# A change to a kernel

A Trainium2 kernel in raw Bass. Each change is traced through the code before it is run; then its result is given, and at the end why.

## The inputs

From the reference program:

~~~python
kernel_name = 'mk_perceiver_d1_seqx_r2_de0d68'
~~~

The reference program's inputs, by name, type and shape:

~~~text
x: float32 [8, 128, 512]
ctx_1024: float32 [8, 2048, 512]
L0_xattn_Wq: float32 [512, 512]
L0_xattn_bq: float32 [512]
L0_xattn_Wk: float32 [512, 512]
L0_xattn_bk: float32 [512]
L0_xattn_Wv: float32 [512, 512]
L0_xattn_bv: float32 [512]
L0_xattn_Wo: float32 [512, 512]
L0_xattn_bo: float32 [512]
L0_attn_w_in: float32 [512, 2048]
L0_attn_b_in: float32 [2048]
L0_attn_w_conv: float32 [4, 1024]
L0_attn_b_conv: float32 [1024]
L0_attn_w_x: float32 [1024, 96]
L0_attn_w_dt: float32 [64, 1024]
L0_attn_A_log: float32 [1024, 16]
L0_attn_D: float32 [1024]
L0_attn_w_out: float32 [1024, 512]
L0_ffn_dw_kernel: float32 [512, 1, 3]
L0_ffn_dw_bias: float32 [512]
L0_ffn_pw_w: float32 [512, 512]
L0_ffn_pw_b: float32 [512]
L0_ffn_router_w: float32 [8, 512]
L0_ffn_router_b: float32 [8]
L0_ffn_expert_w: float32 [8, 512, 512]
L0_ffn_expert_b: float32 [8, 512]
L0_ffn_out_w: float32 [512, 512]
L0_ffn_out_b: float32 [512]
L0_ffn_norm_w: float32 [512]
L0_ffn_ff_down_w: float32 [128, 512]
L0_ffn_ff_down_b: float32 [128]
L0_ffn_ff_up_w: float32 [512, 128]
L0_ffn_ff_up_b: float32 [512]
~~~

## The kernel

This version passes the check below. Parts that the changes do not touch are left out, as marked.

~~~python
from contextlib import ExitStack
from dataclasses import dataclass
import concourse.bass as bass
from concourse import mybir
F32 = mybir.dt.float32
F32R = mybir.dt.float32r
U32 = mybir.dt.uint32
ALU = mybir.AluOpType
ACT = mybir.ActivationFunctionType
AX = mybir.AxisListType
P = 128
BANK = 512
B, L, D = 8, 128, 512
KC = D // P
T = B * L
SKV = 2048
H, DH = 16, 32
HG = P // DH
# ... lines 19 to 23 left out
class Stage:
    def __init__(self, nc, ctx, prefix):
        self.nc, self.ctx, self.prefix = nc, ctx, prefix
    def sb(self, name, shape, dt=F32):
        return self.ctx.enter_context(self.nc.sbuf_tensor(f"{self.prefix}_{name}", shape, dt))
    def ps(self, name, shape):
        return self.ctx.enter_context(self.nc.psum_tensor(f"{self.prefix}_{name}", shape, F32))
    def sems(self, *names):
        return [self.ctx.enter_context(self.nc.semaphore(f"{self.prefix}_{n}")) for n in names]
@dataclass
class Mixing:
    SIGNALS = ("o_made", "added", "chain", "var_ready", "root_ready", "scaled", "normed", "turned", "hi_out", "lo_out",
               "biased", "wi_hi_out", "wi_lo_out", "a_stored")
# ... lines 37 to 57 left out
    a_stored: object
    def quarter(self, n):
        return slice(self.ORDER[n] * BANK, (self.ORDER[n] + 1) * BANK)
def layer_norm_steps(eng, x, out, stats, mv, rstd, root_ready, var_ready, chain, done, b, base):
# ... lines 62 to 65 left out
    eng.tensor_scalar(rstd, mv[:, 1:2], EPS, None, ALU.add).then_inc(var_ready, 1)
# ... lines 67 to 70 left out
def queries(nc, x, wq_t, bq, ident_dram, ident, xt, to_split, q_scratch, q_stored):
    with ExitStack() as ctx:
        st = Stage(nc, ctx, "q")
# ... lines 74 to 85 left out
        (w_in, chain, var_ready, root_ready, scaled, normed, turned, hi_out, lo_out, split_hi, wq_lo_out, q_made,
         q_out) = st.sems("w_in", "chain", "var_ready", "root_ready", "scaled", "normed", "turned", "hi_out", "lo_out",
                          "split_hi", "wq_lo_out", "q_made", "q_out")
        x_in = st.sems("x_in0", "x_in1")
        whole_in = st.sems(*[f"whole_in{n}" for n in range(len(to_split))])
# ... lines 91 to 94 left out
        def _(sp):
            def load_whole(n):
                sp.dma_start(whole[:, n], to_split[n][0]).then_inc(whole_in[n], 16)
            for half in range(2):
                bs = slice(B // 2 * half, B // 2 * (half + 1))
                sp.dma_start(xt[:, bs], x[bs].rearrange("b l d -> l b d")).then_inc(x_in[half], 16)
                if half == 0:
                    sp.dma_start(ident[:], ident_dram).then_inc(x_in[0], 16)
# ... lines 103 to 112 left out
        def _(act):
# ... lines 114 to 122 left out
            def normalise(b):
# ... lines 124 to 126 left out
                nc.scalar.activation(xn[:, b % 2], xt[:, b, :], ACT.Identity, bias=shift_by[:, b:b + 1],
                                     scale=rstd[:, b:b + 1]).then_inc(normed, 1)
# ... lines 129 to 152 left out
        def _(dve):
            def statistics(b):
# ... lines 155 to 160 left out
                dve.tensor_scalar(rstd[:, b:b + 1], mv[:, b, 1:2], EPS, None, ALU.add).then_inc(var_ready, 1)
# ... lines 162 to 171 left out
            def empty(n):
                bs, m = tile_of(n)
                dve.wait_ge(q_made, n + 1)
                dve.tensor_scalar(q_t[:, bs, m, :], qp[:, n % 4, :].rearrange("p (b l) -> p b l", l=L),
                                  bias[:, m:m + 1], float(DH) ** -0.5, ALU.add, ALU.mult).then_inc(q_out, 1)
# ... lines 177 to 188 left out
        def _(pe):
            pe.wait_ge(x_in[0], 32)
            def project(n):
# ... lines 192 to 195 left out
                for k in range(KC):
                    if n == 0:
                        pe.wait_ge(wq_lo_out, k + 1)
                    x_hi, x_lo = (part[:, k, g * BANK:(g + 1) * BANK] for part in (xn_hi, xn_lo))
# ... lines 200 to 203 left out
            for b in range(B):
# ... lines 205 to 207 left out
                for k in range(KC):
                    mm = pe.transpose(tp[:, b % 2, k * L:(k + 1) * L], xn[:, b % 2, k * P:(k + 1) * P], ident[:])
# ... lines 210 to 218 left out
def attention(nc, ctx_t, w_hi, w_lo, c_hi, c_lo, bk, bv, ident, q_scratch, q_stored, kv_scratch, a_scratch, mix):
    with ExitStack() as ctx:
        st = Stage(nc, ctx, "a")
        wk_hi, wk_lo, wv_hi, wv_lo = w_hi[:, 0], w_lo[:, 0], w_hi[:, 1], w_lo[:, 1]
        xres, wo, xn_hi, xn_lo, ln = mix.xres, mix.wo, mix.xn_hi, mix.xn_lo, mix
        raw = st.sb("raw", [P, KC, BANK])
        k_new = st.sb("k_new", [P, 2, BANK])
        v_new = st.sb("v_new", [P, 2, D])
        v = st.sb("v", [P, 2, SKV // P, P])
        stack = st.sb("stack", [P, RING, BANK])
# ... lines 229 to 241 stand in the diff
        rstd, shift_by = st.sb("rstd", [P, B]), st.sb("shift_by", [P, B])
        xn = k_new
        at = v_new[:].rearrange("p s (k l) -> p s k l", k=KC)
        ones = st.sb("ones", [P, L])
        bias_k = st.sb("bias_k", [P, KC])
        bias_v = st.sb("bias_v", [P, D])
        inv_t = st.sb("inv_t", [P, L])
        s_ps = st.ps("s", [P, CH, BANK])
# ... lines 250 to 260 stand in the diff
        stack_in = st.sems(*[f"stack_in{s}" for s in range(RING)])
        q_in = st.sems(*[f"q_in{m}" for m in range(KC)])
        v_in = st.sems("v_in0", "v_in1")
        at_in = st.sems("at_in0", "at_in1")
        block = ctx.enter_context(nc.Block())
        AHEAD = 2
        GROUPS = H // HG
        quarter = lambda r: slice(DH * r, DH * r + DH)
# ... lines 269 to 272 left out
        LAST = H * (B - 1)
        half_no = lambda h, s: LAST + 2 * h + s
# ... lines 275 to 281 left out
        def _(sp):
            sp.dma_start(bias_k[:], bk).then_inc(small_in, 16)
            sp.dma_start(bias_v[:], bv.partition_broadcast(P)).then_inc(small_in, 16)
            def load_raw(b, c, k):
                sp.dma_start(raw[:, k], ctx_t[b, c, :, k]).then_inc(raw_in[k], 16)
            def load_queries(b, m):
                for r in range(HG):
                    sp.dma_start(q_stack[quarter(r), HG * m:HG * m + HG, :],
                                 q_scratch[b, m].rearrange("(p d) l -> d p l", d=DH)).then_inc(q_in[m], 16)
# ... lines 291 to 296 left out
            def store_keys(b, c, p):
                sp.wait_ge(k_out, H * b + HG * c + p + 1)
                sp.dma_start(kv_scratch[b, 0, p, :, cols_of(c)], k_new[:, p % 2]).then_inc(k_stored[p % 2], 16)
            def store_values(b, c, p):
                sp.wait_ge(v_out, H * b + HG * c + p + 1)
                sp.dma_start(kv_scratch[b, 1, :, :, (KV * c + p) * P:(KV * c + p + 1) * P].rearrange("g p n -> p g n"),
                             v_new[:, p % 2].rearrange("p (g n) -> p g n", n=P)).then_inc(v_stored[p % 2], 16)
            def refill_raw(b, c, k):
                sp.wait_ge(clo_out, KC * (CH * b + c - AHEAD) + k + 1)
# ... lines 306 to 321 left out
            def slot(b, g, p, projects, final):
                h = HG * g + p
                if h < H - RING:
                    sp.wait_ge(scored, H * b + h + 1 if projects or h == 0 else half_no(h, 1))
                    sp.wait_ge(k_stored[(g + 1) % 2], 16 * 2 * CH * (b + 1))
                    load_stack(b, h + RING)
                if p == 1:
                    if g >= 2:
                        sp.wait_ge(weighed, CH * (GROUPS * b + g - 1))
# ... lines 331 to 333 left out
                if projects:
                    if p == HG - 1:
                        sp.wait_ge(scored, H * b + h + 1)
                        load_queries(b + 1, g)
                    store_keys(b + 1, g, p)
                    if h >= H - RING:
                        sp.wait_ge(scored, H * b + h + 1)
# ... lines 341 to 345 left out
            def store_out(b, g):
                sp.wait_ge(out_ready, GROUPS * b + g + 1)
                sp.dma_start(a_scratch[b, :, g, :], out_t[:, g % 2, :]).then_inc(ln.a_stored, 16)
# ... lines 349 to 360 left out
            def load_mixer_weights(n):
                for k in range(KC):
                    if n:
                        sp.wait_ge(ln.wi_lo_out, KC * (n - 1) + k + 1)
                    else:
                        sp.wait_ge(clo_out, KC * (CH * (B - 1) + CH - 1 - AHEAD) + k + 1)
                    sp.dma_start(raw[:, k], mix.w_in[:, k, mix.quarter(n)]).then_inc(raw_in[k], 16)
            def load_outputs(j):
                if j >= 2:
                    sp.wait_ge(ln.o_made, j - 1)
                sp.wait_ge(ln.a_stored, 16 * GROUPS * (j + 1))
                sp.dma_start(at[:, j % 2], a_scratch[j]).then_inc(at_in[j % 2], 16)
            sp.dma_start(wo[:], mix.wo_t).then_inc(small_in, 16)
            sp.dma_start(bo_all[:], mix.bo.partition_broadcast(P)).then_inc(small_in, 16)
# ... lines 375 to 390 left out
        def _(pool):
            nc.gpsimd.memset(ones[:], 1.0).then_inc(ones_out, 1)
            def split_rest(b, c, k):
                pool.wait_ge(chi_out, KC * (CH * b + c - AHEAD) + k + 1)
                s = (c + CH) % 2
                nc.gpsimd.tensor_tensor(c_lo[:, s, k], raw[:, k], c_hi[:, s, k].bitcast(F32),
                                        ALU.subtract).then_inc(clo_out, 1)
            def add_weights(b, g, p, fresh):
                n, w = H * b + HG * g + p, pt_head(g, p)
                pool.wait_ge(exped, n + 1)
                if not (fresh and g == 0 and p == 0):
                    pool.wait_ge(quartered, n)
                nc.gpsimd.tensor_tensor(half[:], w[:, 0:2], w[:, 2:4], ALU.add).then_inc(halved, 1)
                pool.wait_ge(halved, n + 1)
                if not (fresh and g == 0 and p == 0):
                    pool.wait_ge(parted, n)
                nc.gpsimd.tensor_tensor(fourth[:], half[:, 0], half[:, 1], ALU.add).then_inc(quartered, 1)
# ... lines 408 to 414 stand in the diff
            for k in range(KC):
                split_rest(1, 0, k)
            def heads(b, fresh, projects, final):
                for g in range(GROUPS):
                    for p in range(HG):
                        add_weights(b, g, p, fresh)
# ... lines 421 to 430 left out
            def add_output_bias(j):
                nc.gpsimd.tensor_tensor(xres[:, j, :], xres[:, j, :], bo_all[:], ALU.add).then_inc(ln.biased, 1)
            pool.wait_ge(small_in, 64)
            for h in range(H):
# ... lines 435 to 442 left out
        def _(act):
            act.wait_ge(small_in, 32)
            def split_head(b, c, k):
                act.wait_ge(projected, 2 * CH * (CH * b + c - 1))
                act.wait_ge(raw_in[k], 16 * (CH * b + c - AHEAD + 1))
                nc.scalar.copy(c_hi[:, (c + CH) % 2, k], raw[:, k]).then_inc(chi_out, 1)
            def bias_keys(b, c, p, src, fresh=False):
                if not (fresh and c == 0 and p < 2):
                    act.wait_ge(k_stored[p % 2], 16 * (2 * CH * b + 2 * c + p // 2))
                act.wait_ge(projected, 2 * H * b + tile_no(c, p, 0) + 1)
                nc.scalar.activation(k_new[:, p % 2], src, ACT.Identity, bias=bias_k[:, p:p + 1]).then_inc(k_out, 1)
            def exponentials(b, g, p, fresh, halves=False):
                act.wait_ge(shifted, half_no(HG * g + p, 1) if halves else H * b + HG * g + p + 1)
                if not (fresh and g == 0):
# ... lines 457 to 473 stand in the diff
            for c in range(CH):
                for p in range(HG):
                    t = tile_no(c, p, 0)
                    bias_keys(0, c, p, s_ps[:, t % CH, :], True)
# ... lines 478 to 493 stand in the diff
            with act.Fori(1, B - 2) as b:
                heads(b, False, True, False)
            heads(B - 2, False, True, True)
            def round_mixer_weights(n, k):
                act.wait_ge(projected, 2 * H * B)
# ... lines 499 to 503 left out
            def normalise(j):
# ... lines 505 to 509 left out
                nc.scalar.activation(xn[:, j % 2], xres[:, j, :], ACT.Identity, bias=shift_by[:, j:j + 1],
                                     scale=rstd[:, j:j + 1]).then_inc(ln.normed, 1)
            def round_turned(j):
                act.wait_ge(ln.turned, j + 1)
                nc.scalar.copy(xn_hi[:, j], p_ps[:, 1].rearrange("p (k l) -> p k l", k=KC)).then_inc(ln.hi_out, 1)
# ... lines 515 to 521 left out
                if batch_at(h, 5) is not None:
                    normalise(batch_at(h, 5))
                if batch_at(h, 7) is not None:
                    round_turned(batch_at(h, 7))
# ... lines 526 to 532 stand in the diff
                mixer_rows(h)
        @block.vector
        def _(dve):
            dve.wait_ge(small_in, 32)
            def bias_values(b, c, p, src, fresh=False):
                if not (fresh and c == 0 and p < 2):
                    dve.wait_ge(v_stored[p % 2], 16 * (2 * CH * b + 2 * c + p // 2))
                dve.wait_ge(projected, 2 * H * b + tile_no(c, p, 1) + 1)
                dve.tensor_tensor(v_new[:, p % 2], src, bias_v[:], ALU.add).then_inc(v_out, 1)
            def top_of_blocks(n, fresh=False):
                dve.wait_ge(scored, n + 1)
                if not fresh:
                    dve.wait_ge(top_turned, n)
                dve.tensor_reduce(top[:], s_ps[:].rearrange("p i n -> p (i n)").rearrange("p (k q) -> p q k", q=L),
                                  AX.X, ALU.max).then_inc(blocked, 1)
# ... lines 548 to 554 stand in the diff
                if not fresh:
                    dve.wait_ge(exped, n)
                dve.tensor_tensor(shift[:].rearrange("p (k q) -> p k q", q=L),
                                  s_ps[:].rearrange("p i n -> p (i n)").rearrange("p (k q) -> p k q", q=L),
                                  neg_rows[:].unsqueeze(1).to_broadcast([P, SKV // P, L]), ALU.add).then_inc(shifted, 1)
            def top_of_half(h, s):
                dve.wait_ge(scored, half_no(h, s))
                dve.wait_ge(top_turned, half_no(h - 1, s) if h >= 2 else LAST + 1)
                dve.tensor_reduce((top_late if s else top)[:], place_of(s).rearrange("p i n -> p (i n)")
# ... lines 564 to 570 stand in the diff
                dve.wait_ge(exped, LAST + h)
                dve.tensor_tensor(shift[:, in_half(s)].rearrange("p (k q) -> p k q", q=L),
                                  place_of(s).rearrange("p i n -> p (i n)").rearrange("p (k q) -> p k q", q=L),
                                  neg_rows[:].unsqueeze(1).to_broadcast([P, HALF * KV, L]), ALU.add)\
                   .then_inc(shifted, 1)
            def finish_group(b, g, stored):
                dve.wait_ge(totaled, GROUPS * b + g + 1)
                dve.reciprocal(inv_t[:], o_ps[:, L:2 * L]).then_inc(inv_out, 1)
                dve.wait_ge(inv_out, GROUPS * b + g + 1)
                if stored:
                    dve.wait_ge(ln.a_stored, 16 * (GROUPS * b + g - 1))
                dve.tensor_tensor(out_t[:, g % 2, :], o_ps[:, :L], inv_t[:], ALU.mult).then_inc(out_ready, 1)
# ... lines 583 to 588 left out
            def slot(b, g, p, first):
                n = H * b + HG * g + p + 1
# ... lines 591 to 597 left out
                bias_values(b + 1, g, p, p_ps[:, 1])
# ... lines 599 to 605 left out
            def add_output(j):
                dve.wait_ge(ln.o_made, j + 1)
                dve.wait_ge(ln.biased, j + 1)
                dve.tensor_tensor(xres[:, j, :], xres[:, j, :], p_ps[:, 0], ALU.add).then_inc(ln.added, 1)
# ... lines 610 to 612 left out
            def variance(j):
# ... lines 614 to 616 left out
                dve.tensor_scalar(rstd[:, j:j + 1], mv[:, j, 1:2], EPS, None, ALU.add).then_inc(ln.var_ready, 1)
# ... lines 618 to 623 left out
            def rest_of_turned(j):
                dve.wait_ge(ln.hi_out, j + 1)
                dve.tensor_tensor(xn_lo[:, j], p_ps[:, 1].rearrange("p (k l) -> p k l", k=KC),
# ... lines 627 to 636 left out
            for h in range(1, H):
# ... lines 638 to 647 left out
            mixer_rows(H)
            mixer_rows(H + 1)
            finish_group(B - 1, GROUPS - 1, True)
            for h in heads_and_after[H + 1:]:
                mixer_rows(h)
        @block.tensor
        def _(pe):
# ... lines 655 to 658 left out
            def split_done(b, c):
                pe.wait_ge(clo_out, KC * (CH * b + c - AHEAD + 1))
            def keys(b, c, p, out, ks):
                part_of = slice(p * P, (p + 1) * P)
                for k in ks:
                    mm = three(out, wk_hi[:, k, part_of], wk_lo[:, k, part_of], c_hi[:, c % 2, k, :], c_lo[:, c % 2, k, :],
                               k == 0, k == KC - 1)
                if ks[-1] == KC - 1:
                    mm.then_inc(projected, 1)
            def values(b, c, p, out):
# ... lines 669 to 672 left out
                mm.then_inc(projected, 1)
            for c in range(CH):
                if c >= AHEAD:
                    split_done(0, c)
                for p in range(HG):
                    t = tile_no(c, p, 0)
                    if t >= CH:
                        pe.wait_ge(k_out, t // 2 - 1)
                    keys(0, c, p, s_ps[:, t % CH, :], range(KC))
                    if t >= CH:
                        pe.wait_ge(v_out, t // 2 - 1)
                    values(0, c, p, s_ps[:, (t + 1) % CH, :])
            def scores(b, h):
                pe.wait_ge(stack_in[h % RING], 64 * (H // RING * b + h // RING + 1))
                pe.wait_ge(q_in[h // HG], 64 * (b + 1))
                for j in range(KV):
                    for r in range(CH):
                        mm = pe.matmul(s_ps[:, r, j * P:(j + 1) * P], stack[quarter(r), h % RING, j * P:(j + 1) * P],
                                       q_stack[quarter(r), h, :], start=True, stop=True, tile_position=(DH * r, 0))
                mm.then_inc(scored, 1)
            def half_scores(h, s):
                pe.wait_ge(stack_in[h % RING], 64 * (H // RING * (B - 1) + h // RING + 1))
                pe.wait_ge(q_in[h // HG], 64 * B)
                pe.wait_ge(shifted, half_no(h - 1, s) if h >= 2 else LAST + 1)
                for j in range(KV):
                    for i in range(HALF):
                        r = HALF * s + i
                        mm = pe.matmul(place_of(s)[:, i, j * P:(j + 1) * P], stack[quarter(r), h % RING, j * P:(j + 1) * P],
                                       q_stack[quarter(r), h, :], start=True, stop=True, tile_position=(DH * r, 0))
                mm.then_inc(scored, 1)
            def turn_half(h, s):
# ... lines 704 to 723 stand in the diff
                    pe.wait_ge(v_in[g % 2], 16 * (GROUPS // 2 * b + g // 2 + 1))
                    if not (fresh and g == 0):
                        pe.wait_ge(out_ready, GROUPS * b + g)
                for j in range(KV):
                    for q in range(HG):
                        mm = pe.matmul(o_ps[DH * q:DH * q + DH, :L], v[:, g % 2, KV * i + j, DH * q:DH * q + DH],
                                       pt_chunk(g, q, i)[:, j * L:(j + 1) * L], start=(i == 0 and j == 0),
                                       stop=(i == CH - 1 and j == KV - 1), tile_position=(0, DH * q))
# ... lines 732 to 741 stand in the diff
            pe.wait_ge(k_out, H)
# ... lines 743 to 749 stand in the diff
                elif not first:
                    weigh(b - 1, GROUPS - 1, p, False)
            def slot(b, g, p, first):
                h = HG * g + p
                n = H * b + h + 1
                pe.wait_ge(shifted, n)
                if h + 1 < H:
                    scores(b, h + 1)
                else:
                    scores(b + 1, 0)
                weigh_last(b, g, p, first)
                if p == 0:
                    split_done(b + 1, g)
# ... lines 763 to 770 stand in the diff
                for g in range(GROUPS):
                    for p in range(HG):
                        slot(b, g, p, first)
            heads(0, True)
            with pe.Fori(1, B - 1) as b:
                heads(b, False)
            def project_output(h, lag, ks):
                j = batch_at(h, lag)
                if j is not None:
                    if ks[0] == 0:
                        pe.wait_ge(small_in, 64)
# ... lines 782 to 784 left out
                        else:
                            pe.wait_ge(k_out, H * B)
                    for k in ks:
                        mm = pe.matmul(p_ps[:, 0], at[:, j % 2, k], wo[:, k, :], start=(k == 0), stop=(k == KC - 1))
                    if ks[-1] == KC - 1:
                        mm.then_inc(ln.o_made, 1)
            def turn_normalised(h):
                j = batch_at(h, 7)
                if j is not None:
# ... lines 794 to 796 left out
                    else:
                        pe.wait_ge(v_out, H * B)
                    for k in range(KC):
                        mm = pe.transpose(p_ps[:, 1, k * L:(k + 1) * L], xn[:, j % 2, k * P:(k + 1) * P], ident[:])
                    mm.then_inc(ln.turned, 1)
            weigh_last(B - 1, 0, 0, False)
            for h in range(1, H):
                for s in range(2):
                    half_scores(h, s)
                turn_half(h, 0)
                turn_normalised(h)
# ... lines 808 to 814 stand in the diff
            for i in range(CH):
                weigh(B - 1, GROUPS - 1, i, False)
                if i == 1:
                    turn_normalised(H + 1)
            for h in heads_and_after[H + 1:]:
# ... lines 820 to 824 left out
G, BG = 2, B // 2
def mixer_in(nc, a_scratch, mix, wi_hi, wi_lo, b_in, w_conv, b_conv, w_x, ident, to_load, bc_scratch, rows, u, gate, xd):
    with ExitStack() as ctx:
        st = Stage(nc, ctx, "m")
        xres, wo, xn_hi, xn_lo, ln = mix.xres, mix.wo, mix.xn_hi, mix.xn_lo, mix
        J = B - 1
        at = st.sb("at", [P, KC, L])
# ... lines 832 to 846 left out
        (w_in_s, i_made, i_out, taps, conv_done, u_done, padded, xd_made, xd_out, a_in) = st.sems(
            "w_in", "i_made", "i_out", "taps", "conv_done", "u_done", "padded", "xd_made", "xd_out", "a_in")
        wi_in = st.sems("wi_in0", "wi_in1")
        block = ctx.enter_context(nc.Block())
        ORDER = [c for q in mix.ORDER for c in range(KC * q, KC * q + KC)]
        tiles = [(c, g) for g in range(G) for c in ORDER[:KC]] + [(c, g) for c in ORDER[KC:] for g in range(G)]
        number = {tile: n for n, tile in enumerate(tiles)}
        @block.sync
        def _(sp):
            for dst, src in ((bi, b_in), (wc, w_conv), (bc, b_conv), (wx, w_x)) + to_load:
                sp.dma_start(dst[:], src).then_inc(w_in_s, 16)
            sp.wait_ge(ln.a_stored, 16 * KC * B)
            sp.dma_start(at[:], a_scratch[J]).then_inc(a_in, 16)
            for s in range(2):
                sp.dma_start(wi_raw[:, s], mix.w_in[:, :, mix.quarter(2 + s)]).then_inc(wi_in[s], 16)
            sp.wait_ge(xd_out, G)
            sp.dma_start(bc_scratch, xd[DTR:XD, :]).then_inc(a_in, 16)
# ... lines 864 to 869 stand in the diff
                nc.gpsimd.tensor_tensor(wi_lo[:, s], wi_raw[:, s], wi_hi[:, s].bitcast(F32), ALU.subtract)\
                    .then_inc(ln.wi_lo_out, 1)
        @block.scalar
        def _(act):
            def round_w(s):
                act.wait_ge(wi_in[s], 16)
                act.wait_ge(i_made, G * KC * (s + 1))
# ... lines 877 to 887 left out
                    nc.scalar.activation(gate[:, c - DT, g * BANK:(g + 1) * BANK], ip[:, n % 4, :], ACT.Silu,
                                         bias=bi[:, c:c + 1]).then_inc(i_out, 1)
            def make_u(c):
                act.wait_ge(conv_done, c + 1)
# ... lines 892 to 898 stand in the diff
            take_projected(1)
            act.wait_ge(ln.scaled, J + 1)
            nc.scalar.activation(xn[:], xres[:, J, :], ACT.Identity, bias=shift_by[:], scale=rstd[:]).then_inc(ln.normed, 1)
            take_projected(2)
            take_projected(3)
# ... lines 904 to 909 stand in the diff
                c, g = tiles[n]
                if g == G - 1 and 1 <= c < DT:
                    make_u(c - 1)
                if n == number[DT + KC, G - 1]:
                    make_u(DT - 1)
        @block.vector
        def _(dve):
            dve.wait_ge(ln.o_made, J + 1)
            dve.wait_ge(ln.biased, J + 1)
            dve.tensor_tensor(xres[:, J, :], xres[:, J, :], op[:, 0, :], ALU.add).then_inc(ln.added, 1)
# ... lines 920 to 924 left out
            dve.tensor_scalar(rstd[:], mv[:, 1:2], EPS, None, ALU.add).then_inc(ln.var_ready, 1)
# ... lines 926 to 933 left out
            for c in range(DT):
                dve.wait_ge(i_out, number[c, G - 1] + 1)
# ... lines 936 to 940 left out
                for k in range(TW - 1):
                    dve.wait_ge(taps, 3 * c + k + 1)
                    dve.scalar_tensor_tensor(out=acc[:, s], in0=xc[:, s, :, k:k + L], scalar=wc[:, c, k:k + 1],
                                             in1=acc[:, s], op0=ALU.mult, op1=ALU.add)\
                       .then_inc(conv_done if k == TW - 2 else taps, 1)
            for g in range(G):
# ... lines 947 to 949 left out
        def _(pe):
            def x_dbl():
                pe.wait_ge(w_in_s, 112)
                pe.wait_ge(u_done, DT)
                for g in range(G):
# ... lines 955 to 958 left out
            def project(n):
# ... lines 960 to 962 left out
                quarter = n // (G * KC)
# ... lines 964 to 974 left out
            for k in range(KC):
                mm = pe.matmul(op[:, 0, :], at[:, k, :], wo[:, k, :], start=(k == 0), stop=(k == KC - 1))
# ... lines 977 to 980 left out
            for k in range(KC):
                mm = pe.transpose(tp[:, k * L:(k + 1) * L], xn[:, k * P:(k + 1) * P], ident[:])
            mm.then_inc(ln.turned, 1)
            pe.wait_ge(ln.lo_out, B)
            for n in range(KC, len(tiles)):
                project(n)
                if n == number[2 * DT - 2, G - 1]:
                    x_dbl()
def mixer_scan(nc, wd, a_neg, dsk, ident, bc_scratch, w_out, rows, places, u, gate, xd):
    with ExitStack() as ctx:
        st = Stage(nc, ctx, "s")
        PAIRS = N // 2
        TILES = G * DT
# ... lines 994 to 1008 left out
        (w_out_in, early_diag, a_ready, zeroed, d_made, soft_out, delta_out, du_out, du_turned, du_t_out, xd_turned,
         b_turned_out, diag_out, even_decayed, odd_decayed, even_driven, odd_driven, even_scanned, odd_scanned,
         even_weighed, odd_weighed, summed, skipped) = st.sems(
# ... lines 1012 to 1014 left out
        row_in = st.sems(*[f"row_in{n}" for n in range(N // 4)])
# ... lines 1016 to 1031 left out
        def _(sp):
            for g in range(G):
# ... lines 1034 to 1047 left out
        def _(pool):
# ... lines 1049 to 1051 left out
            def add_delta(t):
                pool.wait_ge(soft_out, log_no(t))
                nc.gpsimd.tensor_tensor(delta[:, t % 3], delta[:, t % 3], relu[:, t % 2], ALU.add).then_inc(delta_out, 1)
# ... lines 1055 to 1086 left out
        def _(act):
# ... lines 1088 to 1097 left out
            def exp_delta(t):
                act.wait_ge(soft_out, abs_no(t))
                nc.scalar.activation(delta[:, t % 3], delta[:, t % 3], ACT.Exp, scale=-1.0).then_inc(soft_out, 1)
# ... lines 1101 to 1108 left out
            def make_diagonal(k, g):
                if g:
                    act.wait_ge(odd_driven, PAIRS * (DT - 1) + k + 1)
                for b in range(BG):
                    nc.scalar.activation(diag[:, k, b], ident[:], ACT.Copy,
                                         scale=b_turned[:, BG * g + b, 2 * k + 1:2 * k + 2]).then_inc(diag_out, 1)
# ... lines 1115 to 1122 left out
            for t, k, q in steps:
# ... lines 1124 to 1127 left out
                nc.scalar.activation(by_batch(even_decay[:, q % 2, :])[:, :, 1:], by_batch(delta[:, t % 3, :])[:, :, 1:],
                                     ACT.Exp, scale=a_neg[:, t % DT, 2 * k:2 * k + 1]).then_inc(even_decayed, 1)
                if q >= 3:
                    act.wait_ge(odd_scanned, q - 2)
                nc.scalar.activation(by_batch(odd_decay[:, q % 3, :])[:, :, 1:], by_batch(delta[:, t % 3, :])[:, :, 1:],
                                     ACT.Exp, scale=a_neg[:, t % DT, 2 * k + 1:2 * k + 2]).then_inc(odd_decayed, 1)
# ... lines 1134 to 1148 left out
        def _(dve):
# ... lines 1150 to 1157 left out
            def first_delta(t):
                dve.wait_ge(soft_out, log_no(t))
                dve.scalar_tensor_tensor(out=delta[:, t], in0=y_ps[:, t, :], scalar=0.0, in1=delta[:, t], op0=ALU.max,
                                         op1=ALU.add).then_inc(delta_out, 1)
# ... lines 1162 to 1175 left out
            def scan_even(t, k, q):
# ... lines 1177 to 1180 left out
                dve.tensor_tensor_scan(even_state[:, q % 2, :], even_decay[:, q % 2, :], even_drive[:, q % 3], 0.0,
                                       ALU.mult, ALU.add).then_inc(even_scanned, 1)
            def scan_odd(t, k, q):
# ... lines 1184 to 1187 left out
                dve.tensor_tensor_scan(odd_state[:, q % 2], odd_decay[:, q % 3], odd_drive[:, q % 2, :], 0.0,
                                       ALU.mult, ALU.add).then_inc(odd_scanned, 1)
# ... lines 1190 to 1197 left out
            def finish(t):
                d = t % DT
                dve.wait_ge(summed, odd_sum_no(PAIRS * (t + 1) - 1))
                dve.scalar_tensor_tensor(out=y_ps[:, t % 2, :], in0=u[:, d, cols_of(t)], scalar=dsk[:, d:d + 1],
                                         in1=y_ps[:, t % 2, :], op0=ALU.mult, op1=ALU.add).then_inc(skipped, 1)
# ... lines 1203 to 1280 left out
def experts(nc, w, ident, iota, rows, x_hi, x_lo, ew_hi, ew_lo, pw, xres, u, u_place, r_scratch, out):
    with ExitStack() as ctx:
        st = Stage(nc, ctx, "e")
        ones = st.sb("ones", [P, P])
# ... lines 1285 to 1324 left out
        (ew_in, ew_hi_out, ew_lo_out, w_hi_out, wo_lo_out, u_hi_out, u_lo_out, ow_in) = st.sems(
            "ew_in", "ew_hi_out", "ew_lo_out", "w_hi_out", "wo_lo_out", "u_hi_out", "u_lo_out",
            "ow_in")
        (w_in, made, chain, rooted, turned, copied, padded, first_tap, taps, y_hi_out, lo_out, silu_out, x1_out, x1_hi_out,
         lg_out, dstep, astep, act_out, weighed, comb_lo_out, hp_out, ss_made, rows_made, added, h_out, fd_made, f_made,
         fin_out, stored) = st.sems(
# ... lines 1331 to 1333 left out
        route_in = st.sems("route_in0", "route_in1")
# ... lines 1335 to 1353 left out
        def _(sp):
# ... lines 1355 to 1364 left out
            def load_route(e):
                if e >= 2:
                    sp.wait_ge(weighed, 2 * NT * (e - 1))
# ... lines 1368 to 1385 left out
        def _(pool):
            nc.gpsimd.memset(xf_t[:, :, :, 0:K3 - 1], 0.0).then_inc(padded, 1)
            nc.gpsimd.memset(ones[:], 1.0).then_inc(padded, 1)
# ... lines 1389 to 1408 left out
            nc.gpsimd.memset(h_t, 0.0).then_inc(padded, 1)
            for e in range(2, E):
                for half in range(2):
                    rest_of_expert(e, half)
                if e == 2:
                    for b in range(B):
                        nc.gpsimd.tensor_tensor(xres[:, b, :], xres[:, b, :], fub[:], ALU.add).then_inc(padded, 1)
# ... lines 1416 to 1418 left out
        def _(act):
# ... lines 1420 to 1428 left out
            def normalise(b):
# ... lines 1430 to 1434 left out
                nc.scalar.activation(xn[:, b % 2], xres[:, b, :], ACT.Identity, bias=shift_by[:, b:b + 1],
                                     scale=rstd[:, b:b + 1]).then_inc(rooted, 1)
# ... lines 1437 to 1439 left out
            def start_convolution(n):
# ... lines 1441 to 1445 left out
                nc.scalar.activation(by_batch(conv[:, k, cols]), xf_t[:, k, BG * (n // KC):BG * (n // KC) + BG, K3 - 1:],
                                     ACT.Identity, bias=dwb[:, k:k + 1], scale=dw[:, k, K3 - 1:K3]).then_inc(first_tap, 1)
# ... lines 1448 to 1484 left out
            def silu_expert(e, n):
                i = NT * e + n
                act.wait_ge(made, expert_no(i))
                if i >= ACTS:
                    act.wait_ge(weighed, 2 * (i - ACTS + 1))
                nc.scalar.activation(act_e[:, i % ACTS], ps[:, i % 4, :], ACT.Silu, bias=eb[:, e, n % KC:n % KC + 1])\
                    .then_inc(act_out, 1)
            def round_combined(n):
                k, cols = tile_of(n)
                act.wait_ge(weighed, 2 * (UNITS - NT + n + 1))
# ... lines 1495 to 1514 left out
        def _(dve):
            def finish_convolution(n):
# ... lines 1517 to 1519 left out
                for j in range(K3 - 1):
                    if j:
                        dve.wait_ge(taps, 2 * n + j)
                    dve.scalar_tensor_tensor(out=c, in0=xf_t[:, k, BG * (n // KC):BG * (n // KC) + BG, j:j + L],
                                             scalar=dw[:, k, j:j + 1], in1=c, op0=ALU.mult, op1=ALU.add).then_inc(taps, 1)
            def statistics(b):
                dve.wait_ge(made, b + 1)
                dve.tensor_tensor(xres[:, b, :], xres[:, b, :], ps[:, b % 4, :], ALU.add).then_inc(chain, 1)
# ... lines 1528 to 1532 left out
                dve.tensor_scalar(rstd[:, b:b + 1], mv[:, b, 1:2], EPS, None, ALU.add).then_inc(chain, 1)
# ... lines 1534 to 1544 left out
            for b in range(B):
# ... lines 1546 to 1550 left out
                if b == 4:
                    dve.wait_ge(padded, PAD)
# ... lines 1553 to 1560 left out
            for n in range(NT):
# ... lines 1562 to 1564 left out
                dve.tensor_tensor(by_batch(x1_t[:, k, cols]), xf_t[:, k, BG * g:BG * g + BG, K3 - 1:], by_batch(h_t[:, k, cols]),
                                  ALU.add).then_inc(x1_out, 1)
# ... lines 1567 to 1666 left out
        def _(pe):
# ... lines 1668 to 1771 left out
            def spread(g):
# ... lines 1773 to 1811 left out
def layer(nc, a, out):
# ... lines 1813 to 1817 left out
    with ExitStack() as ctx:
        st = Stage(nc, ctx, "l")
# ... lines 1820 to 1825 left out
        ident, xres, wo = st.sb("ident", [P, P]), st.sb("xres", [P, B, D]), st.sb("wo", [P, KC, D])
# ... lines 1827 to 1889 left out
~~~

## The check

Each version is built for the chip and then run in the instruction-level simulator with its race detector on. The run must end, and the outputs must be finite and agree with the reference within bounds. A version can fail by a data race, a semaphore race, a deadlock, NaN or inf, wrong values, a read of memory that it has not written, or a refusal by the build. The simulator fills memory that was never written with NaN and refuses most reads of bytes that still belong to an earlier tile. The race detector takes semaphore waits and drains, with what follows from them, as order. Queue order serves between TensorE's matmuls and transposes, except in the row-tile case below; on another engine it does not order a compute instruction's write after an earlier compute instruction's read, whatever the distance. It also counts as data races, when nothing orders them, two engines on one PSUM bank and 32-partition quadrant, reads included; two matmuls from different row tiles of one tiling mode into one bank and quadrant; and two Pool instructions in which different Q7 cores both read or both write the same 16 partitions, the cores being counted from each operand's start partition. A wait on an engine's compute instruction covers its earlier compute instructions. Most reads of SBUF or PSUM bytes last written under another tensor's name are refused, padding included.

## Change 1, to the kernel above

~~~diff
--- before.py
+++ after.py
@@ -229,13 +229,12 @@
         q_stack = st.sb("q_stack", [P, H, L])
         top, top_late = st.sb("top", [P, L]), st.sb("top_late", [P, L])
         neg_max = st.sb("neg_max", [P, 1])
-        neg_wide = st.sb("neg_wide", [P, L])
         neg_rows = st.sb("neg_rows", [P, L])
         shift = st.sb("shift", [P, SKV])
         pt = st.sb("pt", [P, HG, CH, BANK])
         half = st.sb("half", [P, 2, BANK])
         fourth = st.sb("fourth", [P, BANK])
-        part = st.sb("part", [P, 2, HG, 2 * L])
+        part = st.sb("part", [P, 2, HG, L])
         out_t = st.sb("out_t", [P, 2, L])
         bo_all = st.sb("bo", [P, D])
         stats, mv = st.sb("stats", [P, B, 6]), st.sb("mv", [P, B, 2])
@@ -250,11 +249,11 @@
         o_ps = st.ps("o", [P, BANK])
         m_ps = st.ps("m", [P, BANK])
         p_ps = st.ps("pj", [P, 2, BANK])
-        (small_in, chi_out, clo_out, projected, k_out, v_out, ones_out, scored, blocked, top_turned, negated, widened,
-         neg_turned, rows_out, shifted, exped, halved, quartered, parted, weighed, totaled, inv_out, out_ready) = st.sems(
+        (small_in, chi_out, clo_out, projected, k_out, v_out, ones_out, scored, blocked, top_turned, negated,
+         spread, rows_out, shifted, exped, halved, quartered, paired, parted, weighed, totaled, inv_out, out_ready) = st.sems(
             "small_in", "chi_out", "clo_out", "projected", "k_out", "v_out", "ones_out", "scored", "blocked",
-            "top_turned", "negated", "widened", "neg_turned", "rows_out", "shifted", "exped", "halved", "quartered",
-            "parted", "weighed", "totaled", "inv_out", "out_ready")
+            "top_turned", "negated", "spread", "rows_out", "shifted", "exped", "halved", "quartered",
+            "paired", "parted", "weighed", "totaled", "inv_out", "out_ready")
         raw_in = st.sems(*[f"raw_in{k}" for k in range(KC)])
         k_stored = st.sems("k_stored0", "k_stored1")
         v_stored = st.sems("v_stored0", "v_stored1")
@@ -408,7 +407,9 @@
                 pool.wait_ge(quartered, n + 1)
                 if not (fresh and g <= 1):
                     pool.wait_ge(totaled, GROUPS * b + g - 1)
-                nc.gpsimd.tensor_tensor(part[:, g % 2, p], fourth[:, 0:2 * L], fourth[:, 2 * L:], ALU.add).then_inc(parted, 1)
+                nc.gpsimd.tensor_tensor(fourth[:, 0:2 * L], fourth[:, 0:2 * L], fourth[:, 2 * L:], ALU.add).then_inc(paired, 1)
+                pool.wait_ge(paired, n + 1)
+                nc.gpsimd.tensor_tensor(part[:, g % 2, p], fourth[:, 0:L], fourth[:, L:2 * L], ALU.add).then_inc(parted, 1)
             for c in range(AHEAD, CH):
                 for k in range(KC):
                     split_rest(0, c, k)
@@ -457,17 +458,12 @@
                     act.wait_ge(weighed, CH * (GROUPS * b + g - 1) + p + 1)
                     act.wait_ge(halved, HG * (GROUPS * b + g))
                 nc.scalar.activation(pt_head(g, p), shift[:].rearrange("p (i n) -> p i n", n=BANK), ACT.Exp).then_inc(exped, 1)
-            def widen_negative(n, fresh=False):
-                act.wait_ge(negated, n + 1)
-                if not fresh:
-                    act.wait_ge(neg_turned, n)
-                nc.scalar.activation(neg_wide[:], ones[:], ACT.Copy, scale=neg_max[:, 0:1]).then_inc(widened, 1)
             def copy_last_negative(h):
-                act.wait_ge(neg_turned, LAST + h + 1)
+                act.wait_ge(spread, LAST + h + 1)
                 act.wait_ge(shifted, half_no(h - 1, 1))
                 nc.scalar.copy(neg_rows[:], m_ps[:, 2 * L:3 * L]).then_inc(rows_out, 1)
             def copy_negative(n, fresh=False):
-                act.wait_ge(neg_turned, n + 1)
+                act.wait_ge(spread, n + 1)
                 if not fresh:
                     act.wait_ge(shifted, n)
                 nc.scalar.copy(neg_rows[:], m_ps[:, L:2 * L]).then_inc(rows_out, 1)
@@ -478,16 +474,14 @@
                     if c >= 1:
                         split_head(0, c + 1, p)
             act.wait_ge(ones_out, 1)
-            widen_negative(0, True)
             copy_negative(0, True)
             def heads(b, fresh, projects, final):
                 for g in range(GROUPS):
                     for p in range(HG):
                         exponentials(b, g, p, fresh)
+                        copy_negative(H * b + HG * g + p + 1)
                         if projects and not (final and g == CH - 1):
                             split_head(b + 1, g + 1, p)
-                        widen_negative(H * b + HG * g + p + 1)
-                        copy_negative(H * b + HG * g + p + 1)
                         if projects:
                             bias_keys(b + 1, g, p, p_ps[:, 0])
             heads(0, True, True, False)
@@ -526,7 +520,6 @@
             for h in range(H):
                 exponentials(B - 1, h // HG, h % HG, False, h >= 1)
                 if h + 1 < H:
-                    widen_negative(LAST + h + 1)
                     copy_last_negative(h + 1)
                     mixer_rows(h + 1)
             for h in heads_and_after[H - 1:]:
@@ -548,7 +541,7 @@
             def negative_top(n, fresh=False):
                 dve.wait_ge(top_turned, n + 1)
                 if not fresh:
-                    dve.wait_ge(widened, n)
+                    dve.wait_ge(spread, n)
                 dve.tensor_reduce(neg_max[:], m_ps[:, :L], AX.X, ALU.max, negate=True).then_inc(negated, 1)
             def shift_scores(n, fresh=False):
                 dve.wait_ge(rows_out, n + 1)
@@ -564,7 +557,7 @@
                                   .rearrange("p (k q) -> p q k", q=L), AX.X, ALU.max).then_inc(blocked, 1)
             def negative_of_halves(h):
                 dve.wait_ge(top_turned, half_no(h, 1))
-                dve.wait_ge(widened, LAST + h)
+                dve.wait_ge(spread, LAST + h)
                 dve.tensor_reduce(neg_max[:], m_ps[:, :2 * L], AX.X, ALU.max, negate=True).then_inc(negated, 1)
             def shift_half(h, s):
                 dve.wait_ge(rows_out, LAST + h + 1)
@@ -704,20 +697,16 @@
                 pe.wait_ge(blocked, half_no(h, s))
                 pe.wait_ge(negated, LAST + h)
                 pe.transpose(m_ps[:, s * L:(s + 1) * L], (top_late if s else top)[:], ident[:]).then_inc(top_turned, 1)
-            def turn_last_negative(h):
-                pe.wait_ge(widened, LAST + h + 1)
-                pe.wait_ge(rows_out, LAST + h)
-                pe.transpose(m_ps[:, 2 * L:3 * L], neg_wide[:], ident[:]).then_inc(neg_turned, 1)
+            def spread_negative(n, at, fresh=False):
+                pe.wait_ge(negated, n + 1)
+                if not fresh:
+                    pe.wait_ge(rows_out, n)
+                pe.transpose(m_ps[:, at * L:(at + 1) * L], neg_max[:].to_broadcast([P, L]), ident[:]).then_inc(spread, 1)
             def turn_top(n, fresh=False):
                 pe.wait_ge(blocked, n + 1)
                 if not fresh:
                     pe.wait_ge(negated, n)
                 pe.transpose(m_ps[:, :L], top[:], ident[:]).then_inc(top_turned, 1)
-            def turn_negative(n, fresh=False):
-                pe.wait_ge(widened, n + 1)
-                if not fresh:
-                    pe.wait_ge(rows_out, n)
-                pe.transpose(m_ps[:, L:2 * L], neg_wide[:], ident[:]).then_inc(neg_turned, 1)
             def weigh(b, g, i, fresh):
                 if i == 0:
                     pe.wait_ge(exped, HG * (GROUPS * b + g + 1))
@@ -732,10 +721,9 @@
                 mm.then_inc(weighed, 1)
                 if i == CH - 1:
                     pe.wait_ge(parted, HG * (GROUPS * b + g + 1))
-                    for j in range(2):
-                        for q in range(HG):
-                            mm = pe.matmul(o_ps[DH * q:DH * q + DH, L:2 * L], ones[:, :DH], part[:, g % 2, q, j * L:(j + 1) * L],
-                                           start=(j == 0), stop=(j == 1), tile_position=(0, DH * q))
+                    for q in range(HG):
+                        mm = pe.matmul(o_ps[DH * q:DH * q + DH, L:2 * L], ones[:, :DH], part[:, g % 2, q],
+                                       start=True, stop=True, tile_position=(0, DH * q))
                     mm.then_inc(totaled, 1)
             pe.wait_ge(small_in, 32)
             pe.wait_ge(ones_out, 1)
@@ -743,7 +731,7 @@
             pe.wait_ge(v_out, H)
             scores(0, 0)
             turn_top(0, True)
-            turn_negative(0, True)
+            spread_negative(0, 1, True)
             def weigh_last(b, g, p, first):
                 if g >= 1:
                     weigh(b, g - 1, p, first)
@@ -763,8 +751,9 @@
                 pe.wait_ge(k_out, H * (b + 1) + HG * g + p)
                 keys(b + 1, g, p, p_ps[:, 0], range(2))
                 turn_top(n)
-                keys(b + 1, g, p, p_ps[:, 0], range(2, KC))
-                turn_negative(n)
+                keys(b + 1, g, p, p_ps[:, 0], range(2, KC - 1))
+                spread_negative(n, 1)
+                keys(b + 1, g, p, p_ps[:, 0], range(KC - 1, KC))
                 pe.wait_ge(v_out, H * (b + 1) + HG * g + p)
                 values(b + 1, g, p, p_ps[:, 1])
             def heads(b, first):
@@ -808,7 +797,7 @@
                 project_output(h, 2, (1,))
                 turn_half(h, 1)
                 project_output(h, 2, (2,))
-                turn_last_negative(h)
+                spread_negative(LAST + h, 2)
                 weigh_last(B - 1, h // HG, h % HG, False)
                 project_output(h, 1, (0,))
                 project_output(h, 2, (3,))
@@ -864,6 +853,7 @@
             sp.wait_ge(a_in, 32)
         @block.gpsimd
         def _(pool):
+            pool.wait_ge(ln.a_stored, 16 * KC * B)
             nc.gpsimd.memset(xc[:, :, :, 0:TW - 1], 0.0).then_inc(padded, 1)
             for s in range(2):
                 pool.wait_ge(ln.wi_hi_out, 2 * KC + s + 1)
@@ -892,7 +882,6 @@
                 nc.scalar.activation(u[:, c, :], acc[:, c % 2].rearrange("p b l -> p (b l)"), ACT.Silu,
                                      bias=bc[:, c:c + 1]).then_inc(u_done, 1)
             act.wait_ge(w_in_s, 112)
-            act.wait_ge(padded, 1)
             take_projected(0)
             act.wait_ge(ln.var_ready, J + 1)
             nc.scalar.activation(rstd[:], rstd[:], ACT.Sqrt).then_inc(ln.root_ready, 1)
@@ -904,6 +893,8 @@
             act.wait_ge(ln.turned, J + 1)
             nc.scalar.copy(xn_hi[:, J], tp.rearrange("p (k l) -> p k l", k=KC)).then_inc(ln.hi_out, 1)
             for n in range(KC, len(tiles)):
+                if n == G * KC:
+                    act.wait_ge(padded, 1)
                 if n in (G * KC, 2 * G * KC):
                     round_w(n // (G * KC) - 1)
                 take_projected(n)
~~~

### Trace

1. The hunks, in order.
- Buffers: `neg_wide` (512 B per partition) goes; `part` becomes `[P, 2, HG, L]` (8192 to 4096 B). Later attention tensors move down about 4.6 KB.
- Semaphores: `widened` and `neg_turned` go; `spread` and `paired` come.
- Pool `add_weights`: an in-place pair sum in `fourth`, then the sum into `part`.
- ACT: `widen_negative` goes; `copy_negative` and `copy_last_negative` wait on `spread`; `copy_negative` moves ahead of `split_head`.
- The last-batch call to `widen_negative` goes.
- DVE: `negative_top` and `negative_of_halves` wait on `spread`.
- PE: `spread_negative` transposes `neg_max` broadcast into `m_ps`; totals become one matmul per `q`; `keys` splits into k = 0..1, 2, 3; the last batch uses column block 2.
- `mixer_in`: Pool waits for `a_stored` before the `xc` memset; ACT's `padded` wait moves to `n == G * KC`.

2. Broadcast operand. `neg_max[:].to_broadcast([P, L])` is an SBUF fp32 read: partitions on dim 0, then a step of 0 over 128 elements. The Trainium skill describes later dims as element steps along the partition, so a step of 0 rereads one value. in.T @ identity gives out[i, j] = neg_max[j] for every i, which is what the transpose of `neg_wide` gave. The output is 128 fp32 columns in one bank. The operand is well formed.

3. Does `neg_max` have ordered writer and reader? The DVE writes it and increments `negated`; PE runs `pe.wait_ge(negated, n + 1)`. For reuse, `dve.wait_ge(spread, n)` must see spreads 0..n-1 complete.
- n = 0: fresh, with no prior reader.
- n = 1: DVE needs `spread` 1, from `spread_negative(0, 1, True)`.
- n = 112 (LAST, from slot b = 6, h = 15): DVE needs 112, which spreads 0..111 give.
- Halves, h = 1: `dve.wait_ge(spread, LAST + h)` asks for 113, given by spread 112; PE then calls `spread_negative(LAST + 1, 2)`, waiting for `negated` 114 and `rows_out` 113.
- h = 15: `spread` 127 beforehand, `negated` 128 afterwards.
RAW and WAR both have waits.

4. `m_ps` is a single bank, so any two engines in it must be ordered, even at different columns. Can PE's `turn_top(n)` write columns 0:128 while ACT copies columns 128:256 of the previous spread? The PE slot begins with `pe.wait_ge(shifted, n)`; the `shift_scores` behind that count has waited for `rows_out` n, so ACT's copy n-1 is finished. DVE's read of the transposed `top` in `m_ps` ends at `negated` n+1, which `spread_negative` awaits, and ACT reads only after `spread` n+1. In the last batch `half_scores(h, s)` waits for `half_no(h - 1, s)` of `shifted`; the shift behind that has waited for `rows_out` LAST+h, so copy h-1 is done before `turn_half(h, 0)`. For h = 1 the wait is LAST+1, behind copy LAST. No bank conflict follows.

5. ACT order: can `copy_negative` ahead of `split_head` close a cycle? Take slot b=0, g=0, p=0. `copy_negative(1)` needs spread 1. PE needs `shifted` 1, then `split_done(1, 0)` = clo_out 4*(4-2+1) = 12: chunks (0,2), (0,3) and (1,0), all split before `heads`. It needs `k_out` 16, also earlier. Then `turn_top(1)` and the DVE answer.
At g=1, p=0 PE needs `clo_out` 16, whose last split ACT issues in slot (0,3), after a copy whose spread PE issued in slot (0,3). `split_head(1, 1, p)` waits projected 2*4*(4+1-1) = 32, all from the first batch's projections. At b=6 the splits stop at g=3, as before. `weigh(b, g-1, 3)` needs `parted` of the older group; Pool's work for it depends on older slots. There is no cycle in the printed waits.

6. The `keys` split. `range(2, KC - 1)` is k=2 and does not increment; `range(KC - 1, KC)` is k=3 with stop and one increment of `projected`. Start stays on k=0. The spread writes `m_ps`, another bank than `p_ps[:, 0]`, so its flags leave the open group intact. One increment per tile remains.

7. Pool. Head n: `fourth` is written with `quartered` n+1, which is awaited; the in-place sum signals `paired`; `pool.wait_ge(paired, n + 1)` stands before the read of `fourth[:, 0:L]` and `fourth[:, L:2 * L]`. Input and output of the in-place add have identical start and step. At head n+1, `fourth` is rewritten after `pool.wait_ge(parted, n)` with the new n, covering the final read. All operands start at partition 0, so each Q7 core keeps its partitions. By b=7 the count is 128, one increment per head. `totaled` still guards reuse of `part`, though that wait now stands before the in-place sum too; the later write follows it.

8. Totals. Four column blocks of `fourth` fold into two, then one; one ones-matmul sums partitions. The old two-step accumulation had the same sum. `start=True` clears the bits of bank × quadrant q only, and the weighing group at `o_ps[:, :L]` has already stopped. Output partitions 32q..32q+31 are separate column tiles. `part[:, g % 2, q]` is [P, 128], matching the output width. Values agree to rounding.

9. `mixer_in`. The layout shift may put `xc` over `out_t`, whose last store reads it by DMA. Pool now waits 16*KC*B = 512, which is 16*GROUPS*B, and SP already waits for that count. Nothing in those stores waits on `padded`, so no hang arises.
Does the DVE still see padded `xc`? `take_projected` fills `xc` or `gate` by c. `ORDER` is left out, but `make_u(DT - 1)` at `number[DT + KC, G - 1]` and `x_dbl` after `2 * DT - 2` fit a first quarter of gate chunks, followed by the xc quarters. So n = 0..7 do not write `xc`, and ACT waits for `padded` at n=8. DVE's first `i_out` wait, on `number[0, 1]`, comes after that, so the memset is ordered transitively.

10. Remaining layout question: do other early writes, such as the `ones` memset, the `bias_v` load or mixer loads before `a_stored`, now meet bytes still in DMA? The tensor lists at 74-85 and 832-846 are left out, so no overlap can be formed. References to the removed names in left-out lines are equally unseen.

11. Weighing. No printed line yields a fault. The riskiest new access is PE's direct read of `neg_max` with the write into the shared `m_ps` bank; `pe.wait_ge(negated, n + 1)`, `pe.wait_ge(rows_out, n)` and the DVE's `spread` wait close it. The residual risk is a race from moved tensors in hidden allocations. The forecast is a pass.

Verdict before the run: it passes the check (chance of passing: 75 in 100).

### Result

The version passed the check. It also gave the right result on a Trainium2 chip.

## Why change 1 passed

A near version failed with a data race:

~~~text
RaceCondition: Single-core race (core 0)
WRITE(m_xc) without proper synchronization with prior op READ(a_out_t) that updates l_a_stored to 496, but this WRITE only waited on l_a_stored >= 480. The prior op is SDMA packets on HWDGE queue of SP (qSPDynamicHW) engines 0,1,2,3,4,5,6,7,8,9,10,11,12,13,14,15 (#1114 on engine 0).
Prior Instruction I-2033 :  SP DMACopy wait:S[a_out_ready]>=31 out=[dt.float32@a_scratch_set+459008:[[512, 128], [1, 128]]] in=[dt.float32@a_out_t_set:[[256, 128], [1, 128]]] queue=qSPDynamicHW mode=Copy oob_is_err=True cce_op=AluOpType.bypass single_packet=False ant_dge_precooked=True  update:S[l_a_stored]+=16
[cut]
~~~

From that version to this one:

~~~diff
--- before.py
+++ after.py
@@ -854,4 +854,5 @@
         @block.gpsimd
         def _(pool):
+            pool.wait_ge(ln.a_stored, 16 * KC * B)
             nc.gpsimd.memset(xc[:, :, :, 0:TW - 1], 0.0).then_inc(padded, 1)
             for s in range(2):
@@ -882,5 +883,4 @@
                                      bias=bc[:, c:c + 1]).then_inc(u_done, 1)
             act.wait_ge(w_in_s, 112)
-            act.wait_ge(padded, 1)
             take_projected(0)
             act.wait_ge(ln.var_ready, J + 1)
@@ -894,4 +894,6 @@
             nc.scalar.copy(xn_hi[:, J], tp.rearrange("p (k l) -> p k l", k=KC)).then_inc(ln.hi_out, 1)
             for n in range(KC, len(tiles)):
+                if n == G * KC:
+                    act.wait_ge(padded, 1)
                 if n in (G * KC, 2 * G * KC):
                     round_w(n // (G * KC) - 1)
~~~

The change takes `neg_wide` and half of `part` out of the attention stage, so later tensors move down, and the mixer's `xc` comes to lie on bytes that `out_t` held. The stores in `store_out` still read `out_t` by DMA when the next stage starts.

In the near version Pool's memset of `xc[:, :, :, 0:TW - 1]` was ordered only after `l_a_stored >= 480`. The message names the other side: the SP copy from `a_out_t`, waiting on `a_out_ready` 31, which brings `l_a_stored` to 496. The stores in all give 16 * 32 = 512.

Here `pool.wait_ge(ln.a_stored, 16 * KC * B)` asks for 16 * 4 * 8 = 512, the full count, so every read of `out_t` has landed before the memset. The rule is in the message, and the Trainium skill's DMA page agrees: a completion semaphore's full count is what shows that a DMA is done.

That wait delays `padded`, so ACT's wait on it moves to `n == G * KC`, which is n = 8; that the move avoids a stall or a hang is not run. The memset still has to precede DVE's taps. They follow `i_out` of projections that ACT issues after its `padded` wait, if the first eight tiles are gate chunks, as the places of `make_u(DT - 1)` and `x_dbl` suggest but, with `ORDER` left out, do not prove.

The trace in hindsight. Step 9 decided it: it found the possible overlap of `xc` with `out_t` and closed it with the wait for 512, which the near version's message confirms as the real risk. Its order of chunks was inferred, because `ORDER` is left out.

Step 7 holds in "that wait now stands before the in-place sum too": the `totaled` wait stays where it was, the in-place sum now comes between it and the write of `part`, and that write is still guarded.

Recounted and right: 12 for `split_done(1, 0)`, 32 for `split_head(1, 1, p)`, 512 for `a_stored`. The pass settles step 10's doubt about other moved tensors for the simulator's race detector.

To carry over. When a change shrinks or removes buffers in one stage, check each early write of the next stage that may now land on bytes a DMA of the earlier stage still reads, and that its wait asks for the DMAs' full count.
